# A change to a kernel

A Trainium2 kernel in raw Bass. Each change is traced through the code before it is run; then its result is given, and at the end why.

## The inputs

The reference program's inputs, by name, type and shape:

~~~text
L0_attn_a_x: float32 [16, 256, 128]
L0_attn_a_rms_w: float32 [128]
L0_attn_a_in_W: float32 [128, 512]
L0_attn_a_in_b: float32 [512]
L0_attn_a_conv_w: float32 [256, 4]
L0_attn_a_conv_b: float32 [256]
L0_attn_a_A_log: float32 [256, 16]
L0_attn_a_dbc_W: float32 [256, 48]
L0_attn_a_dbc_b: float32 [48]
L0_attn_a_dup_W: float32 [16, 256]
L0_attn_a_dup_b: float32 [256]
L0_attn_a_out_W: float32 [256, 128]
L0_attn_a_out_b: float32 [128]
L0_attn_b_W_in: float32 [512, 128]
L0_attn_b_b_in: float32 [512]
L0_attn_b_W_out: float32 [128, 128]
L0_attn_b_b_out: float32 [128]
L0_ffn_gate_w: float32 [16, 128]
L0_ffn_expert_bias: float32 [16]
L0_ffn_w_gate: float32 [16, 128, 128]
L0_ffn_w_up: float32 [16, 128, 128]
L0_ffn_w_down: float32 [16, 128, 128]
L0_ffn_shared_gate_w: float32 [128, 128]
L0_ffn_shared_up_w: float32 [128, 128]
L0_ffn_shared_down_w: float32 [128, 128]
~~~

## The kernel

This version passes the check below. Parts that the changes do not touch are left out, as marked.

~~~python
import concourse.bass as bass
from concourse import mybir
from contextlib import ExitStack
FP32 = mybir.dt.float32
FP16 = mybir.dt.float16
ALU = mybir.AluOpType
ACT = mybir.ActivationFunctionType
AX = mybir.AxisListType
P = 128
NB, T, DM = 16, 256, 128
TT = T // P
NT = NB * TT
DI, NS, DTR, KC = 256, 16, 16, 4
DC = DI // P
# ... lines 15 to 25 left out
class Chain:
    def __init__(self, eng, sem):
        self.eng, self.sem, self.n = eng, sem, 0
    def link(self, ins):
        self.n += 1
        ins.then_inc(self.sem, 1)
        self.eng.wait_ge(self.sem, self.n)
    def end(self):
        if self.n:
            self.eng.sem_inc(self.sem, -self.n)
        self.n = 0
def take(eng, sem, n=1):
    eng.wait_ge(sem, n)
    eng.sem_inc(sem, -n)
class Lagged:
    def __init__(self, eng, sem, lag, n, which=None):
        self.eng, self.sem, self.lag, self.n = eng, sem, lag, n
# ... lines 43 to 47 left out
    def wait(self, k, first=False):
# ... lines 49 to 51 left out
    def end(self, first, last):
        if not last:
            self.eng.sem_inc(self.sem, -self.count(self.start(first), self.n - self.lag))
def mamba_layer(nc, sems, x_sb, w, ident, half):
    ctx = ExitStack()
    with ctx:
        def sb(name, shape, dt=FP32):
            return ctx.enter_context(nc.sbuf_tensor("m_" + name, shape, dt))
        def pb(name, dt=FP32, width=512):
            return ctx.enter_context(nc.psum_tensor("m_" + name, [P, width], dt))
        def sem(name):
            return sems.enter_context(nc.semaphore("m_" + name))
        in_w = sb("in_w", [P, 2 * DI])
        in_b = sb("in_b", [P, 2 * DC])
        rms_w = sb("rms_w", [P, 1])
        conv_w = sb("conv_w", [P, DC, KC])
        conv_b = sb("conv_b", [P, DC])
        neg_a = sb("neg_a", [P, DC, NS])
        dbc_w = sb("dbc_w", [P, DC, P])
        dbc_b = sb("dbc_b", [P, 1])
        dup_w = sb("dup_w", [3 * DTR + 1, DI])
        out_w = sb("out_w", [P, DC, DM])
        out_b = sb("out_b", [P, DM])
        pick = sb("pick", [96, 2 * NS, P], FP16)
        stats = sb("stats", [P, TT, 6])
        mv = sb("mv", [P, TT, 2])
        nrm = sb("nrm", [P, 4, TT])
        xn = sb("xn", [P, TT, DM])
        z = sb("z", [P, TT, DM])
        hT = sb("hT", [P, T])
        xpad = sb("xpad", [P, DC, KC - 1 + T])
        conv = sb("conv", [P, DC, T])
        xs = sb("xs", [P, DC, T])
        bcd = sb("bcd", [P, T])
        bc_hi = sb("bc_hi", [96, T], FP16)
        sp = sb("sp", [P, DC, T])
        gate = sb("gate", [P, 2, DC, T])
        delta = sb("delta", [P, 2, DC, T])
        dx = sb("dx", [P, 2, DC, T])
        bc = sb("bc", [96, 2, T], FP16)
        decay = sb("decay", [P, 4, 2, DC, T])
        h = sb("h", [P, 4, 2, DC, T])
        c_sb = sb("c_sb", [P, 2, 2 * T])
        hc = sb("hc", [P, 4, 2, DC, T])
        yg = sb("yg", [P, DC, T])
        b_ps = [pb("b_ps0"), pb("b_ps1")]
        c_ps = [pb("c_ps0"), pb("c_ps1")]
        y_ps = pb("y_ps")
        t0, t1, t2 = pb("t0"), pb("t1"), pb("t2")
        w_loaded = sem("w_loaded")
        w_ready = {e: sem("w_ready_" + e) for e in ("act", "dve", "pool", "pe")}
# ... lines 103 to 108 stand in the diff
        dup_ready, sp_ready, delta_ready = (sem(n) for n in ("dup_ready", "sp_ready", "delta_ready"))
        t2_free = sem("t2_free")
        b_ready, c_ready, decay_ready = sem("b_ready"), sem("c_ready"), sem("decay_ready")
        core_chain, hc_chain, c_chain = sem("core_chain"), sem("hc_chain"), sem("c_chain")
        b_free, c_free, decay_free, h_free, c_sb_free = (sem(n) for n in ("b_free", "c_free", "decay_free", "h_free", "c_sb_free"))
        h_ready, c_sb_ready = sem("h_ready"), sem("c_sb_ready")
        hc_dve, hc_pool = sem("hc_dve"), sem("hc_pool")
        y_ready, yg_ready, o_ready = sem("y_ready"), sem("yg_ready"), sem("o_ready")
        PAIRS = NS // 2
        LAG = 2
        POOL_PAIRS = (1, 2, 3, 4, 6, 7)
        DVE_PAIRS = tuple(m for m in range(PAIRS) if m not in POOL_PAIRS)
        NORM_AFTER, RES_AFTER = 2, 6
        def c_place(m):
            return POOL_PAIRS.index(m) % 2
# ... lines 124 to 129 stand in the diff
            with eng.Fori(0, NB // 2 - 2) as i:
                body(i * 2 + 1, 1)
                body(i * 2 + 2, 0)
            body(NB - 3, (NB - 3) % 2)
            body(NB - 2, (NB - 2) % 2, ahead=False)
            body(NB - 1, (NB - 1) % 2, ahead=False, last=True)
            epilogue()
        block = ctx.enter_context(nc.Block())
        @block.sync
        def _(sp_eng):
            for dst, src in LOADS:
                sp_eng.dma_start(dst[:], src).then_inc(w_loaded, 16)
            sp_eng.dma_start(dup_w[2 * DTR:3 * DTR + 1, :], w["dup_w"]).then_inc(w_loaded, 16)
            sp_eng.wait_ge(w_loaded, 16 * (len(LOADS) + 1))
            for s in w_ready.values():
                sp_eng.sem_inc(s, 1)
        @block.gpsimd
        def _(pool):
            chain = Chain(pool, pool_chain)
            chain.link(nc.gpsimd.memset(pick[:], 0.0))
            nc.gpsimd.memset(bc[:], 0.0)
            nc.gpsimd.memset(xpad[:, :, 0:KC - 1], 0.0)
            chain.link(nc.gpsimd.memset(decay[:, :, :, :, 0:1], 0.0))
            for base in (0, -64):
                chain.link(nc.gpsimd.affine_select(out=pick[:], in_=pick[:], compare_op=ALU.not_equal, fill=1.0,
                                                   base=base, pattern=[[-1, 2 * NS], [0, P]], channel_multiplier=1))
            chain.end()
            pool.wait_ge(w_ready["pool"], 1)
            for s in setup_done.values():
                pool.sem_inc(s, 1)
            def norm():
                c = Chain(pool, pool_chain)
                take(pool, stats_ready)
                c.link(nc.gpsimd.tensor_scalar(nrm[:, 1, :], mv[:, :, 1], LN_EPS, 1.0, ALU.add, ALU.mult))
                c.link(nc.gpsimd.tensor_tensor(nrm[:, 0, :], nrm[:, 1, :], half[:, 0:TT], ALU.pow))
                c.link(nc.gpsimd.tensor_tensor(nrm[:, 1, :], nrm[:, 0, :], nrm[:, 0, :], ALU.mult))
                c.link(nc.gpsimd.tensor_tensor(nrm[:, 1, :], nrm[:, 1, :], mv[:, :, 1], ALU.mult))
                c.link(nc.gpsimd.tensor_scalar(nrm[:, 1, :], nrm[:, 1, :], RMS_EPS, 1.0, ALU.add, ALU.mult))
                c.link(nc.gpsimd.tensor_tensor(nrm[:, 2, :], nrm[:, 1, :], half[:, 0:TT], ALU.pow))
                nc.gpsimd.tensor_tensor(nrm[:, 3, :], nrm[:, 2, :], nrm[:, 0, :], ALU.mult).then_inc(norm_ready, 1)
                c.end()
            def residual(b):
                c = Chain(pool, pool_chain)
# ... lines 173 to 187 stand in the diff
                        ins = nc.gpsimd.tensor_tensor(hc[:, m % 4, :, c], h[:, m % 4, :, c],
                                                      c_sb[:, c_place(m)].rearrange("p (n t) -> p n t", n=2), ALU.mult)
                    ins.then_inc(hc_chain, 1)
                    pool.wait_ge(hc_chain, n + 1)
                    pool.sem_inc(hc_pool, 1)
                    pool.sem_inc(h_free, 1)
# ... lines 194 to 199 stand in the diff
                c_copied.end(first, last)
                pool.sem_inc(hc_chain, -len(POOL_PAIRS))
            batches(pool, body, prologue, lambda: None)
        @block.tensor
        def _(pe):
            pe.wait_ge(w_ready["pe"], 1)
            pe.wait_ge(setup_done["pe"], 1)
            pe.sem_inc(t2_free, 1)
            inputs_made = Lagged(pe, b_free, 1, PAIRS)
            c_copied = Lagged(pe, c_free, 1, PAIRS, POOL_PAIRS)
            products = {"dve": Lagged(pe, hc_dve, LAG, PAIRS, DVE_PAIRS), "pool": Lagged(pe, hc_pool, LAG, PAIRS, POOL_PAIRS)}
            def transpose_z():
                take(pe, z_ready)
                for tt in range(TT):
                    ins = nc.tensor.transpose(t0[:, tt * P:(tt + 1) * P], z[:, tt], ident[:])
                ins.then_inc(zT_ready, 1)
            def project_in():
                take(pe, hT_ready)
                for c in range(DC):
                    ins = nc.tensor.matmul(t1[:, c * T:(c + 1) * T], in_w[:, c * P:(c + 1) * P], hT[:], start=True, stop=True)
                ins.then_inc(x1_ready, 1)
                for c in range(DC):
                    ins = nc.tensor.matmul(t0[:, c * T:(c + 1) * T], in_w[:, (DC + c) * P:(DC + c + 1) * P], hT[:], start=True, stop=True)
                ins.then_inc(g_ready, 1)
            def project_dbc():
                take(pe, xs_ready)
                for c in range(DC):
                    ins = nc.tensor.matmul(t1[:, 0:T], dbc_w[:, c], xs[:, c], start=(c == 0), stop=(c == DC - 1))
                ins.then_inc(dbc_ready, 1)
            def project_delta():
                take(pe, bcd_ready)
                take(pe, t2_free)
                for c in range(DC):
                    ins = nc.tensor.matmul(t2[:, c * T:(c + 1) * T], dup_w[2 * DTR:3 * DTR + 1, c * P:(c + 1) * P],
                                           bcd[2 * DTR:3 * DTR + 1, :], start=True, stop=True)
                ins.then_inc(dup_ready, 1)
            def project_out():
                take(pe, t2_free)
                for tt in range(TT):
                    for c in range(DC):
                        ins = nc.tensor.matmul(t2[:, tt * DM:(tt + 1) * DM], yg[:, c, tt * P:(tt + 1) * P], out_w[:, c],
                                               start=(c == 0), stop=(c == DC - 1))
                ins.then_inc(o_ready, 1)
            def spread(m, p):
                for n in range(2):
                    ins = nc.tensor.matmul(c_ps[m % 2][:, n * T:(n + 1) * T], pick[:, NS + 2 * m + n], bc[:, p], start=True, stop=True)
                if m in POOL_PAIRS:
                    ins.then_inc(c_ready, 1)
                for n in range(2):
                    ins = nc.tensor.matmul(b_ps[m % 2][:, n * T:(n + 1) * T], pick[:, 2 * m + n], bc[:, p], start=True, stop=True)
# ... lines 250 to 257 left out
            def add_states(m):
                for n in range(2):
                    ins = nc.tensor.matmul(y_ps[:], ident[:], hc[:, m % 4, n].rearrange("p c t -> p (c t)"),
                                           start=(m == 0 and n == 0), stop=(m == PAIRS - 1 and n == 1))
                if m == PAIRS - 1:
                    ins.then_inc(y_ready, 1)
            def prologue():
# ... lines 265 to 270 left out
                take(pe, bc_ready)
                spread(0, 0)
            def body(b, p, first=False, ahead=True, last=False):
                for m in range(PAIRS):
                    if m < PAIRS - 1 or not last:
                        wait_banks(m - 1, first)
                    if m == PAIRS - 1 and not last:
                        take(pe, bc_ready)
                        spread(0, 1 - p)
                    elif m < PAIRS - 1:
# ... lines 281 to 283 left out
                    if m >= LAG or not first:
                        wait_products(m - LAG, first)
                        add_states((m - LAG) % PAIRS)
# ... lines 287 to 292 left out
                    if m == 6 and ahead:
                        transpose_z()
                    if m == 7 and ahead:
                        project_in()
                inputs_made.end(first, last)
                c_copied.end(first, last)
                products["dve"].end(first, last)
                products["pool"].end(first, last)
            def epilogue():
                for m in range(PAIRS - LAG, PAIRS):
# ... lines 303 to 308 left out
        def _(act):
            act.wait_ge(w_ready["act"], 1)
            act.wait_ge(setup_done["act"], 1)
            chain = Chain(act, act_chain)
# ... lines 313 to 315 left out
            chain.end()
# ... lines 317 to 324 left out
            def silus(p):
# ... lines 326 to 329 left out
                for c in range(DC):
                    ins = nc.scalar.activation(xs[:, c], conv[:, c], ACT.Silu, bias=conv_b[:, c:c + 1])
                ins.then_inc(xs_ready, 1)
                nc.scalar.preload_act_table_set("natural_log_exp_and_others")
            def read_dbc(p):
                take(act, dbc_ready)
                nc.scalar.activation(bcd[:], t1[:, 0:T], ACT.Identity, bias=dbc_b[:, 0:1]).then_inc(bcd_ready, 1)
                nc.scalar.activation(bc[0:2 * NS, p], t1[0:2 * NS, 0:T], ACT.Identity, bias=dbc_b[0:2 * NS, 0:1])
                nc.scalar.activation(bc_hi[64:96], t1[64:96, 0:T], ACT.Identity, bias=dbc_b[64:96, 0:1]).then_inc(bc_hi_ready, 1)
            def softplus():
                c = Chain(act, act_chain)
# ... lines 341 to 345 left out
                c.end()
            scanned = Lagged(act, decay_free, 3, PAIRS)
            spreads = Lagged(act, c_ready, 0, PAIRS, POOL_PAIRS)
            c_sb_read = Lagged(act, c_sb_free, PAIRS - 1 - POOL_PAIRS[-3], PAIRS, POOL_PAIRS)
            def decays(m, p):
                for n in range(2):
                    for c in range(DC):
                        ins = nc.scalar.activation(decay[:, m % 4, n, c, 1:T], delta[:, p, c, 1:T], ACT.Exp,
# ... lines 354 to 356 left out
                nc.scalar.activation(c_sb[:, c_place(m)], c_ps[m % 2][:], ACT.Copy).then_inc(c_chain, 1)
                act.wait_ge(c_chain, n)
                act.sem_inc(c_sb_ready, 1)
                act.sem_inc(c_free, 1)
            def prologue():
                scale_hT()
                pad_x()
                silus(0)
                read_dbc(0)
                softplus()
                scale_hT()
                take(act, delta_ready)
                decays(0, 0)
            def body(b, p, first=False, ahead=True, last=False):
                for m in range(PAIRS):
                    if m < PAIRS - 1 or not last:
                        scanned.wait(m - 3, first)
                    if m == PAIRS - 1 and not last:
                        take(act, delta_ready)
                        decays(0, 1 - p)
                    elif m < PAIRS - 1:
                        decays(m + 1, p)
                    if m + 1 in POOL_PAIRS:
                        n = POOL_PAIRS.index(m + 1)
                        spreads.wait(m + 1, first)
                        c_sb_read.wait(POOL_PAIRS[n - 2] - (PAIRS if n < 2 else 0), first)
                        copy_c(m + 1, n + 1)
                    if not last:
                        if m == 0:
                            pad_x()
                        if m == 2:
                            silus(1 - p)
                        if m == 3:
                            read_dbc(1 - p)
                        if m == 5:
                            softplus()
                    if m == 6 and ahead:
                        scale_hT()
                scanned.end(first, last)
                spreads.end(first, last)
                c_sb_read.end(first, last)
                act.sem_inc(c_chain, -len(POOL_PAIRS))
            batches(act, body, prologue, lambda: None)
        @block.vector
        def _(dve):
            dve.wait_ge(w_ready["dve"], 1)
            dve.wait_ge(setup_done["dve"], 1)
# ... lines 404 to 410 stand in the diff
                ins.then_inc(stats_ready, 1)
                c.end()
            def normalise(b):
                take(dve, norm_ready)
                for tt in range(TT):
                    ins = nc.vector.tensor_scalar(z[:, tt], x_sb[:, bass.ds(b * TT + tt, 1), :].rearrange("p o d -> p (o d)"), mv[:, tt, 0:1], nrm[:, 3, tt:tt + 1], ALU.subtract, ALU.mult)
                ins.then_inc(z_ready, 1)
                for tt in range(TT):
                    ins = nc.vector.tensor_scalar(xn[:, tt], x_sb[:, bass.ds(b * TT + tt, 1), :].rearrange("p o d -> p (o d)"), mv[:, tt, 0:1], nrm[:, 0, tt:tt + 1], ALU.subtract, ALU.mult)
                ins.then_inc(xn_ready, 1)
            def convolve():
                c = Chain(dve, dve_chain)
                take(dve, xpad_ready)
                for ch in range(DC):
                    ins = nc.vector.tensor_scalar(conv[:, ch], xpad[:, ch, 0:T], conv_w[:, ch, 0:1], None, ALU.mult)
                for k in range(1, KC):
                    c.link(ins)
                    for ch in range(DC):
# ... lines 429 to 444 stand in the diff
                nc.vector.tensor_tensor(yg[:].rearrange("p c t -> p (c t)"), y_ps[:], gate[:, p].rearrange("p c t -> p (c t)"), ALU.mult).then_inc(yg_ready, 1)
            def update(b):
                take(dve, o_ready)
                take(dve, res_ready)
                own = x_sb[:, bass.ds(b * TT, TT), :]
                nc.vector.tensor_tensor(own, t2[:, 0:TT * DM].rearrange("p (a d) -> p a d", a=TT), own, ALU.add).then_inc(t2_free, 1)
            def inputs(m, p):
                out = h[:, m % 4]
                b4 = b_ps[m % 2][:].rearrange("p (n c t) -> p n c t", n=2, c=1).to_broadcast([P, 2, DC, T])
                d4 = dx[:, p].rearrange("p (n c) t -> p n c t", n=1).to_broadcast([P, 2, DC, T])
                nc.vector.tensor_tensor(out, b4, d4, ALU.mult).then_inc(core_chain, 1)
            states_read = Lagged(dve, h_free, 3, PAIRS, POOL_PAIRS)
            def flat(ap):
                return ap.rearrange("p n c t -> p (n c t)")
            def prologue():
# ... lines 460 to 469 stand in the diff
                done = 1
                for m in range(PAIRS):
                    if m == LAG and not first:
                        gate_y(1 - p)
                    if m == 1 and ahead:
# ... lines 475 to 482 stand in the diff
                        make_delta(1 - p)
                    if m == LAG + 1 and not first:
                        update(b - 1)
                    dve.wait_ge(core_chain, done)
                    dve.sem_inc(b_free, 1)
                    dve.wait_ge(decay_ready, m + 1)
                    nc.vector.tensor_tensor_scan(flat(h[:, m % 4]), flat(decay[:, m % 4]), flat(h[:, m % 4]), 0.0, ALU.mult, ALU.add).then_inc(core_chain, 1)
                    done += 1
                    scanned = done
# ... lines 492 to 497 stand in the diff
                    dve.sem_inc(decay_free, 1)
                    if m in POOL_PAIRS:
                        dve.sem_inc(h_ready, 1)
                    else:
                        c4 = c_ps[m % 2][:].rearrange("p (n c t) -> p n c t", n=2, c=1).to_broadcast([P, 2, DC, T])
                        nc.vector.tensor_tensor(hc[:, m % 4], h[:, m % 4], c4, ALU.mult).then_inc(hc_dve, 1)
                states_read.end(first, last)
                dve.sem_inc(decay_ready, -PAIRS)
                if not last:
                    dve.sem_inc(b_ready, -PAIRS)
                    dve.sem_inc(core_chain, 1 - done)
            def epilogue():
                gate_y((NB - 1) % 2)
                update(NB - 1)
            batches(dve, body, prologue, epilogue)
class ExpertWeights:
    def __init__(self, nc, ctx):
        def sb(name, shape, dt=FP16):
            return ctx.enter_context(nc.sbuf_tensor("ew_" + name, shape, dt))
        self.gate_up = [sb(f"gate_up{i}", [P, NE + 1, 2, P]) for i in range(2)]
        self.down = [sb(f"down{i}", [P, NE + 1, DM]) for i in range(2)]
        self.router = [sb(f"router{i}", [P, NE]) for i in range(2)]
        self.bias = sb("bias", [P, NE], FP32)
        self.pick = sb("pick", [4 * NE, NE, P])
def split_expert_weights(nc, ew, w):
    ctx = ExitStack()
    with ctx:
        def sb(name, shape):
            return ctx.enter_context(nc.sbuf_tensor("s_" + name, shape, FP32))
        raw = [sb("gate_up", [P, NE + 1, 2, P]), sb("down", [P, NE + 1, DM]), sb("router", [P, NE])]
        halves = [ew.gate_up, ew.down, ew.router]
        loaded = ctx.enter_context(nc.semaphore("s_loaded"))
        upper = ctx.enter_context(nc.semaphore("s_upper"))
        made = ctx.enter_context(nc.semaphore("s_made"))
        block = ctx.enter_context(nc.Block())
        @block.sync
        def _(sp):
            for dst, name in zip(raw, ("gate_up", "down", "router")):
                sp.dma_start(dst[:], w[name]).then_inc(loaded, 16)
            sp.dma_start(ew.bias[:], w["expert_bias"]).then_inc(loaded, 16)
            sp.wait_ge(loaded, 64)
        @block.scalar
        def _(act):
            act.wait_ge(loaded, 64)
            for src, dst in zip(raw, halves):
                nc.scalar.activation(dst[0][:], src[:], ACT.Copy).then_inc(upper, 1)
        @block.vector
        def _(dve):
            for n, (src, dst) in enumerate(zip(raw, halves)):
                dve.wait_ge(upper, n + 1)
                nc.vector.tensor_tensor(dst[1][:], src[:], dst[0][:], ALU.subtract)
# ... lines 549 to 555 left out
def expert_layer(nc, sems, layer, x_sb, ew, ident, half):
    ctx = ExitStack()
    with ctx:
        tag = f"e{layer}_"
        def sb(name, shape, dt=FP32):
            return ctx.enter_context(nc.sbuf_tensor(tag + name, shape, dt))
        def pb(name):
            return ctx.enter_context(nc.psum_tensor(tag + name, [P, 512], FP32))
        def sem(name):
            return sems.enter_context(nc.semaphore(tag + name))
        NTQ = QC // P
        STEPS = NE + 1
        RING = 4
        stats = sb("stats", [P, NTQ, 6])
        mv = sb("mv", [P, NTQ, 2])
        nrm = sb("nrm", [P, 2, NTQ])
        xn = sb("xn", [P, NTQ, DM])
# ... lines 573 to 591 left out
        pool_chain, dve_chain, core_chain = sem("pool_chain"), sem("dve_chain"), sem("core_chain")
        stats_ready, norm_ready, xn_ready, xT_ready = (sem(n) for n in ("stats_ready", "norm_ready", "xn_ready", "xT_ready"))
# ... lines 594 to 608 left out
        def tile(q, tt):
            return x_sb[:, bass.ds(q * NTQ + tt, 1), :].rearrange("p o d -> p (o d)")
        block = ctx.enter_context(nc.Block())
        @block.gpsimd
        def _(pool):
            nc.gpsimd.memset(comb[:], 0.0).then_inc(zeroed["dve"], 1)
            def norm():
                c = Chain(pool, pool_chain)
                take(pool, stats_ready)
                c.link(nc.gpsimd.tensor_scalar(nrm[:, 1], mv[:, :, 1], LN_EPS, 1.0, ALU.add, ALU.mult))
                nc.gpsimd.tensor_tensor(nrm[:, 0], nrm[:, 1], half[:, 0:NTQ], ALU.pow).then_inc(norm_ready, 1)
                c.end()
            def lower(e):
                pool.wait_ge(h_hi_ready, e + 1)
                k = place(e)
                nc.gpsimd.tensor_tensor(h_lo[:, k], h[:, k], h_hi[:, k], ALU.subtract).then_inc(h_lo_ready, 1)
            def body(q, p, first=False, last=False):
                for e in range(STEPS):
                    if e == 5 and not last:
                        norm()
                    lower(e)
                pool.sem_inc(h_hi_ready, -STEPS)
            chunks(pool, body, norm, lambda: None)
        @block.tensor
        def _(pe):
            def transpose_x():
                take(pe, xn_ready)
                for tt in range(NTQ):
                    ins = nc.tensor.transpose(t_ps[:, tt * P:(tt + 1) * P], xn[:, tt], ident[:])
                ins.then_inc(xT_ready, 1)
            def route(p):
                take(pe, x_ready)
                for tt in range(NTQ):
                    own = slice(tt * P, (tt + 1) * P)
                    for n, (a, r) in enumerate(((x_hi, 0), (x_hi, 1), (x_lo, 0))):
                        ins = nc.tensor.matmul(t_ps[:, tt * NE:(tt + 1) * NE], a[:, p, own], ew.router[r][:], start=(n == 0), stop=(n == 2))
# ... lines 645 to 755 left out
        def _(dve):
            take(dve, zeroed["dve"])
            def statistics(q):
                c = Chain(dve, dve_chain)
                for tt in range(NTQ):
                    ins = nc.vector.bn_stats(stats[:, tt], tile(q, tt))
                c.link(ins)
                for tt in range(NTQ):
                    ins = nc.vector.bn_aggr(mv[:, tt], stats[:, tt])
                ins.then_inc(stats_ready, 1)
                c.end()
            def normalise(q):
                take(dve, norm_ready)
                for tt in range(NTQ):
                    ins = nc.vector.tensor_scalar(xn[:, tt], tile(q, tt), mv[:, tt, 0:1], nrm[:, 0, tt:tt + 1], ALU.subtract, ALU.mult)
                ins.then_inc(xn_ready, 1)
            def lower_x(p):
                take(dve, x_hi_ready)
                nc.vector.tensor_tensor(x_lo[:, p], t_ps[:], x_hi[:, p], ALU.subtract).then_inc(x_ready, 1)
            def choose():
                c = Chain(dve, dve_chain)
                take(dve, th_ready)
                c.link(nc.vector.tensor_scalar(score[:], th[:], 1.0, 0.5, ALU.add, ALU.mult))
                c.link(nc.vector.tensor_tensor(sel[:], score[:], ew.bias[:].rearrange("p (o e) -> p o e", o=1).to_broadcast([P, NTQ, NE]), ALU.add))
# ... lines 780 to 785 left out
                c.link(nc.vector.scalar_tensor_tensor(chosen[:], left[:], TAKEN, score[:], ALU.is_equal, ALU.mult))
                c.link(nc.vector.tensor_reduce(total[:, 0], chosen[:], AX.X, ALU.add))
                c.link(nc.vector.reciprocal(total[:, 1], total[:, 0]))
                for k in range(2):
                    r = total[:, 1].rearrange("p (a o) -> p a o", o=1).to_broadcast([P, NTQ, NE])
                    ins = nc.vector.scalar_tensor_tensor(comb[:, :, 2 * k * NE:(2 * k + 1) * NE], chosen[:], ROUTE_SCALE, r, ALU.mult, ALU.mult)
                ins.then_inc(comb_ready, 1)
                c.end()
            def lower_c(p):
                take(dve, c_hi_ready)
                rows = slice(2 * NE, 4 * NE)
                nc.vector.tensor_tensor(cT[rows, p], t_ps[rows, :], c_hi[rows], ALU.subtract).then_inc(cT_ready, 1)
            def hidden(e, p):
# ... lines 799 to 801 left out
                if e == NE:
                    nc.vector.tensor_tensor(h[:, place(e)], s[:, bank], u_ps[bank][:], ALU.mult).then_inc(h_ready, 1)
                    return
                nc.vector.tensor_tensor(su[:, bank], s[:, bank], u_ps[bank][:], ALU.mult).then_inc(core_chain, 1)
                dve.wait_ge(core_chain, e + 1)
                nc.vector.tensor_tensor(h[:, place(e)], su[:, bank], c_ps[bank][:], ALU.mult).then_inc(h_ready, 1)
            def update(q):
                take(dve, o_ready)
                xs = x_sb[:, bass.ds(q * NTQ, NTQ), :]
                nc.vector.tensor_tensor(xs, t_ps[:].rearrange("p (a d) -> p a d", a=NTQ), xs, ALU.add)
            def prologue():
                statistics(0)
                normalise(0)
# ... lines 815 to 817 left out
            def body(q, p, first=False, last=False):
                for e in range(STEPS):
# ... lines 820 to 822 left out
                    if not last:
                        if e == 4:
                            statistics(q + 1)
                        if e == 6:
                            normalise(q + 1)
# ... lines 828 to 837 left out
def attention_layer(nc, sems, x_sb, w, ident, ident16, half):
    ctx = ExitStack()
    with ctx:
        def sb(name, shape, dt=FP32):
            return ctx.enter_context(nc.sbuf_tensor("a_" + name, shape, dt))
        def pb(name, width=512):
            return ctx.enter_context(nc.psum_tensor("a_" + name, [P, width], FP32))
        def sem(name):
            return sems.enter_context(nc.semaphore("a_" + name))
# ... lines 847 to 850 left out
        out_w = sb("out_w", [P, DM])
        out_b = sb("out_b", [P, DM])
        stats = sb("stats", [P, TT, 6])
        mv = sb("mv", [P, TT, 2])
        nrm = sb("nrm", [P, 4, TT])
        xn = sb("xn", [P, TT, DM])
        z = sb("z", [P, TT, DM])
        zT = sb("zT", [P, T])
        res = sb("res", [P, 2, TT, DM])
# ... lines 860 to 879 left out
        pool_chain, dve_chain, act_chain, d_chain = sem("pool_chain"), sem("dve_chain"), sem("act_chain"), sem("d_chain")
        stats_ready, norm_ready, z_ready, zT_ps_ready, zT_ready = (sem(n) for n in ("stats_ready", "norm_ready", "z_ready", "zT_ps_ready", "zT_ready"))
        p_ready, qkvg_ready, hi_ready, sq_ready, v_ready, res_ready = (sem(n) for n in ("p_ready", "qkvg_ready", "hi_ready", "sq_ready", "v_ready", "res_ready"))
# ... lines 883 to 894 left out
        def tile(b, tt):
            return x_sb[:, bass.ds(b * TT + tt, 1), :].rearrange("p o d -> p (o d)")
# ... lines 897 to 900 left out
        def _(sp):
            for dst, name in ((qkvg_w, "qkvg_w"), (qkvg_b, "qkvg_b"), (out_w, "attn_out_w"), (out_b, "attn_out_b")):
# ... lines 903 to 907 left out
        def _(pool):
            chain = Chain(pool, pool_chain)
# ... lines 910 to 914 left out
            chain.end()
# ... lines 916 to 918 left out
            def norm():
                c = Chain(pool, pool_chain)
                take(pool, stats_ready)
                c.link(nc.gpsimd.tensor_scalar(nrm[:, 1], mv[:, :, 1], LN_EPS, 1.0, ALU.add, ALU.mult))
                c.link(nc.gpsimd.tensor_tensor(nrm[:, 0], nrm[:, 1], half[:, 0:TT], ALU.pow))
                c.link(nc.gpsimd.tensor_tensor(nrm[:, 1], nrm[:, 0], nrm[:, 0], ALU.mult))
                c.link(nc.gpsimd.tensor_tensor(nrm[:, 1], nrm[:, 1], mv[:, :, 1], ALU.mult))
                c.link(nc.gpsimd.tensor_scalar(nrm[:, 1], nrm[:, 1], LN_EPS, 1.0, ALU.add, ALU.mult))
                c.link(nc.gpsimd.tensor_tensor(nrm[:, 2], nrm[:, 1], half[:, 0:TT], ALU.pow))
                nc.gpsimd.tensor_tensor(nrm[:, 3], nrm[:, 2], nrm[:, 0], ALU.mult).then_inc(norm_ready, 1)
                c.end()
            def pack(b, p):
                c = Chain(pool, pool_chain)
                take(pool, qkvg_ready)
                for side in range(2):
                    ins = nc.gpsimd.tensor_scalar(qk[:, :, side, :, 0:DH], heads(p, side), 1.0, 1.0, ALU.mult, ALU.mult)
                ins.then_inc(hi_ready, 1)
                for side, at in ((0, 2 * DH), (1, DH)):
                    nc.gpsimd.tensor_scalar(qk[:, :, side, :, at:at + DH], heads(p, side), 1.0, 1.0, ALU.mult, ALU.mult)
                qk_cols = qkvg[:, p, :, 0:2 * W]
                nc.gpsimd.tensor_tensor(square[:], qk_cols, qk_cols, ALU.mult).then_inc(sq_ready, 1)
                nc.gpsimd.tensor_scalar(v[:, p, :, :, 0:DH], heads(p, 2), 1.0, 1.0, ALU.mult, ALU.mult).then_inc(v_ready, 1)
                c.link(nc.gpsimd.tensor_tensor(res[:, p], x_sb[:, bass.ds(b * TT, TT), :], xn[:], ALU.add))
                for tt in range(TT):
                    ins = nc.gpsimd.tensor_tensor(res[:, p, tt], res[:, p, tt], out_b[:], ALU.add)
                ins.then_inc(res_ready, 1)
                c.end()
            def prologue():
                norm()
                pack(0, 0)
            def body(b, p, first=False, last=False):
                if not last:
                    norm()
# ... lines 952 to 954 left out
        def _(pe):
# ... lines 956 to 958 left out
            def transpose_z():
                take(pe, z_ready)
# ... lines 961 to 1006 left out
            def project_out():
                take(pe, oT_ready)
                for tt in range(TT):
                    ins = nc.tensor.matmul(u_ps[:, 512 + tt * DM:512 + (tt + 1) * DM], oT[:, tt * P:(tt + 1) * P], out_w[:], start=True, stop=True)
# ... lines 1011 to 1066 left out
        def _(dve):
# ... lines 1068 to 1070 left out
            def statistics(b):
                c = Chain(dve, dve_chain)
                for tt in range(TT):
                    ins = nc.vector.bn_stats(stats[:, tt], tile(b, tt))
                c.link(ins)
                for tt in range(TT):
                    ins = nc.vector.bn_aggr(mv[:, tt], stats[:, tt])
                ins.then_inc(stats_ready, 1)
                c.end()
            def normalise(b):
                take(dve, norm_ready)
                for out, k in ((xn, 0), (z, 3)):
                    for tt in range(TT):
                        ins = nc.vector.tensor_scalar(out[:, tt], tile(b, tt), mv[:, tt, 0:1], nrm[:, k, tt:tt + 1], ALU.subtract, ALU.mult)
                ins.then_inc(z_ready, 1)
# ... lines 1086 to 1088 left out
            def read_qkvg(p):
                for tt in range(TT):
                    dve.wait_ge(p_ready, tt + 1)
                    ins = nc.vector.tensor_tensor(qkvg[:, p, tt], t_ps[tt][:], qkvg_b[:], ALU.add)
                dve.sem_inc(p_ready, -TT)
                c = Chain(dve, dve_chain)
                c.link(ins)
                dve.sem_inc(qkvg_ready, 1)
                c.end()
            def split_qk(p):
                c = Chain(dve, dve_chain)
                take(dve, hi_ready)
                for side, at in ((0, DH), (1, 2 * DH)):
                    nc.vector.tensor_tensor(qk[:, :, side, :, at:at + DH], heads(p, side), qk[:, :, side, :, 0:DH], ALU.subtract)
                take(dve, sq_ready)
                c.link(nc.vector.tensor_reduce(norms[:, 0], square[:].rearrange("p a (h d) -> p a h d", d=DH), AX.X, ALU.add))
                c.link(nc.vector.tensor_scalar(norms[:, 1], norms[:, 0], -0.5, None, ALU.mult))
# ... lines 1106 to 1108 left out
                for side, at in ((0, 24), (1, 26)):
                    ins = nc.vector.tensor_tensor(qk[:, :, side, :, at + 1], norms[:, 1, :, side * NH:(side + 1) * NH], qk[:, :, side, :, at], ALU.subtract)
                ins.then_inc(qk_ready, 1)
                c.end()
# ... lines 1113 to 1118 left out
            def distances(p):
                for h in range(NH + 1):
                    if h < NH:
                        dve.wait_ge(s_ready, h + 1)
                        nc.vector.tensor_scalar(d[:, p, h], s_ps[h % 2][:], -2.0, 0.0, ALU.mult, ALU.max).then_inc(d_chain, 1)
# ... lines 1124 to 1135 left out
            def norm_and_gate(p):
                c = Chain(dve, dve_chain)
# ... lines 1138 to 1140 left out
                c.link(nc.vector.tensor_scalar(den[:, 0], u[:, :, :, DH], SHEP_EPS, None, ALU.add))
                c.link(nc.vector.reciprocal(den[:, 1], den[:, 0]))
                c.link(nc.vector.tensor_tensor(oh, u[:, :, :, 0:DH], den[:, 1].rearrange("p a (h o) -> p a h o", o=1).to_broadcast([P, TT, NH, DH]), ALU.mult))
                nc.vector.tensor_tensor(oh, oh, heads(p, 3), ALU.mult).then_inc(o_ready, 1)
                c.end()
# ... lines 1146 to 1148 left out
            def update(b, p):
                take(dve, y_ready)
                take(dve, res_ready)
                nc.vector.tensor_tensor(x_sb[:, bass.ds(b * TT, TT), :], u_ps[:, 512:512 + TT * DM].rearrange("p (a d) -> p a d", a=TT), res[:, p], ALU.add)
            def prologue():
                statistics(0)
                normalise(0)
# ... lines 1156 to 1160 left out
            def body(b, p, first=False, last=False):
# ... lines 1162 to 1165 left out
                if not last:
                    normalise(b + 1)
# ... lines 1168 to 1185 left out
def program(nc, x, w, out, layers=("mamba", "experts", "attention", "experts")):
    ctx = ExitStack()
    sems = ctx
    with ctx:
        x_sb = ctx.enter_context(nc.sbuf_tensor("x_sb", [P, NT, DM], FP32))
# ... lines 1191 to 1195 left out
        with nc.Block() as block:
            @block.sync
            def _(sp):
                sp.dma_start(x_sb[:], x.rearrange("b (n p) d -> p (b n) d", p=P)).then_inc(x_loaded, 16)
# ... lines 1200 to 1211 left out
        for n, layer in enumerate(layers):
            if layer == "mamba":
                mamba_layer(nc, sems, x_sb, w, ident, half)
            if layer == "experts":
                expert_layer(nc, sems, n, x_sb, ew, ident, half)
            if layer == "attention":
                attention_layer(nc, sems, x_sb, w, ident, ident16, half)
        stored = ctx.enter_context(nc.semaphore("stored"))
        with nc.Block() as block:
            @block.sync
            def _(sp):
                sp.dma_start(out.rearrange("b (n p) d -> p (b n) d", p=P), x_sb[:]).then_inc(stored, 16)
                sp.wait_ge(stored, 16)
def layout(v):
# ... lines 1226 to 1232 left out
    def spread(m, one):
        bc, dl = m[..., DTR:], m[..., :DTR]
        zero = np.zeros((*m.shape[:-1], 16), m.dtype)
        return np.concatenate([bc, dl, zero[..., :1] + one, zero[..., 1:], bc, zero, zero], -1)
    def rows(m):
        return np.repeat(m.reshape(1, -1), P, 0)
    w = {
# ... lines 1240 to 1243 left out
        "out_w": chunks(a["out_W"]), "out_b": rows(a["out_b"]),
# ... lines 1245 to 1250 left out
    q = b["W_in"].reshape(NH, 4, DH, DM).transpose(1, 0, 2, 3).reshape(4 * NH * DH, DM)
# ... lines 1252 to 1268 left out
~~~

## The check

Each version is built for the chip and then run in the instruction-level simulator with its race detector on. The run must end, and the outputs must be finite and agree with the reference within bounds. A version can fail by a data race, a semaphore race, a deadlock, NaN or inf, wrong values, a read of memory that it has not written, or a refusal by the build. The simulator fills memory that was never written with NaN and refuses most reads of bytes that still belong to an earlier tile. The race detector takes semaphore waits and drains, with what follows from them, as order. Queue order serves between TensorE's matmuls and transposes, except in the row-tile case below; on another engine it does not order a compute instruction's write after an earlier compute instruction's read, whatever the distance. It also counts as data races, when nothing orders them, two engines on one PSUM bank and 32-partition quadrant, reads included; two matmuls from different row tiles of one tiling mode into one bank and quadrant; and two Pool instructions in which different Q7 cores both read or both write the same 16 partitions, the cores being counted from each operand's start partition. A wait on an engine's compute instruction covers its earlier compute instructions. Most reads of SBUF or PSUM bytes last written under another tensor's name are refused, padding included.

## Change 1, to the kernel above

~~~diff
--- before.py
+++ after.py
@@ -103,6 +103,7 @@
         setup_done = {e: sem("setup_done_" + e) for e in ("act", "dve", "pe")}
         pool_chain, dve_chain, act_chain = sem("pool_chain"), sem("dve_chain"), sem("act_chain")
         stats_ready, norm_ready, xn_ready, res_ready = (sem(n) for n in ("stats_ready", "norm_ready", "xn_ready", "res_ready"))
+        delta_made, dx_ready = sem("delta_made"), sem("dx_ready")
         z_ready, zT_ready, hT_ready = sem("z_ready"), sem("zT_ready"), sem("hT_ready")
         x1_ready, g_ready, xpad_ready, conv_ready, xs_ready = (sem(n) for n in ("x1_ready", "g_ready", "xpad_ready", "conv_ready", "xs_ready"))
         dbc_ready, bcd_ready, bc_hi_ready, bc_ready = (sem(n) for n in ("dbc_ready", "bcd_ready", "bc_hi_ready", "bc_ready"))
@@ -124,6 +125,8 @@
         LOADS = [(in_w, w["in_w"]), (in_b, w["in_b"]), (rms_w, w["rms_w"]), (conv_w, w["conv_w"]),
                  (conv_b, w["conv_b"]), (neg_a, w["a_log"]), (dbc_w, w["dbc_w"]), (dbc_b, w["dbc_b"]),
                  (out_w, w["out_w"]), (out_b, w["out_b"])]
+        def tile(b, tt):
+            return x_sb[:, bass.ds(b * TT + tt, 1), :].rearrange("p o d -> p (o d)")
         def batches(eng, body, prologue, epilogue):
             prologue()
             body(0, 0, first=True)
@@ -173,15 +176,30 @@
                 take(pool, xn_ready)
                 own = x_sb[:, bass.ds(b * TT, TT), :]
                 c.link(nc.gpsimd.tensor_tensor(own, own, xn[:], ALU.add))
-                nc.gpsimd.tensor_tensor(own, own, out_b[:].rearrange("p (o d) -> p o d", o=1).to_broadcast([P, TT, DM]), ALU.add).then_inc(res_ready, 1)
-                c.end()
+                c.link(nc.gpsimd.tensor_tensor(own, own, out_b[:].rearrange("p (o d) -> p o d", o=1).to_broadcast([P, TT, DM]), ALU.add))
+                c.end()
+                pool.sem_inc(res_ready, 1)
+            def split_bc(p):
+                take(pool, bc_hi_ready)
+                c = Chain(pool, pool_chain)
+                c.link(nc.gpsimd.tensor_tensor(bc[64:96, p], bcd[64:96], bc_hi[64:96], ALU.subtract))
+                c.end()
+                pool.sem_inc(bc_ready, 1)
+            def make_dx(p):
+                take(pool, delta_made)
+                nc.gpsimd.tensor_tensor(dx[:, p], delta[:, p], xs[:], ALU.mult).then_inc(dx_ready, 1)
             def prologue():
                 for b in range(2):
                     norm()
                     residual(b)
+                    if b == 0:
+                        split_bc(0)
+                        make_dx(0)
             states, c_copied = Lagged(pool, h_ready, 0, PAIRS, POOL_PAIRS), Lagged(pool, c_sb_ready, 0, PAIRS, POOL_PAIRS)
             def body(b, p, first=False, ahead=True, last=False):
                 for n, m in enumerate(POOL_PAIRS):
+                    if m == 6 and not last:
+                        make_dx(1 - p)
                     c_copied.wait(m, first)
                     states.wait(m, first)
                     for c in range(DC):
@@ -194,6 +212,8 @@
                     pool.sem_inc(c_sb_free, 1)
                     if m == NORM_AFTER and ahead:
                         norm()
+                    if m == 4 and not last:
+                        split_bc(1 - p)
                     if m == RES_AFTER and ahead:
                         residual(b + 2)
                 states.end(first, last)
@@ -404,7 +424,7 @@
             def statistics(b):
                 c = Chain(dve, dve_chain)
                 for tt in range(TT):
-                    ins = nc.vector.bn_stats(stats[:, tt], x_sb[:, bass.ds(b * TT + tt, 1), :].rearrange("p o d -> p (o d)"))
+                    ins = nc.vector.bn_stats(stats[:, tt], tile(b, tt))
                 c.link(ins)
                 for tt in range(TT):
                     ins = nc.vector.bn_aggr(mv[:, tt], stats[:, tt])
@@ -429,16 +449,13 @@
                         ins = nc.vector.scalar_tensor_tensor(conv[:, ch], xpad[:, ch, k:k + T], conv_w[:, ch, k:k + 1], conv[:, ch], ALU.mult, ALU.add)
                 ins.then_inc(conv_ready, 1)
                 c.end()
-            def split_bc(p):
-                take(dve, bc_hi_ready)
-                nc.vector.tensor_tensor(bc[64:96, p], bcd[64:96], bc_hi[64:96], ALU.subtract).then_inc(bc_ready, 1)
             def make_delta(p):
                 c = Chain(dve, dve_chain)
                 take(dve, sp_ready)
                 c.link(nc.vector.scalar_tensor_tensor(delta[:, p].rearrange("p c t -> p (c t)"), t2[:], 0.0, sp[:].rearrange("p c t -> p (c t)"), ALU.max, ALU.add))
                 dve.sem_inc(t2_free, 1)
                 dve.sem_inc(delta_ready, 1)
-                c.link(nc.vector.tensor_tensor(dx[:, p], delta[:, p], xs[:], ALU.mult))
+                dve.sem_inc(delta_made, 1)
                 c.end()
             def gate_y(p):
                 take(dve, y_ready)
@@ -460,10 +477,10 @@
                 statistics(0)
                 normalise(0)
                 convolve()
-                split_bc(0)
                 make_delta(0)
                 statistics(1)
                 normalise(1)
+                take(dve, dx_ready)
                 take(dve, b_ready)
                 inputs(0, 0)
             def body(b, p, first=False, ahead=True, last=False):
@@ -475,8 +492,6 @@
                         statistics(b + 2)
                     if m == 2 and not last:
                         convolve()
-                    if m == 4 and not last:
-                        split_bc(1 - p)
                     if m == 5 and ahead:
                         normalise(b + 2)
                     if m == 6 and not last:
@@ -492,6 +507,8 @@
                     if m < PAIRS - 1 or not last:
                         dve.wait_ge(b_ready, m + 1)
                         states_read.wait(m - 3, first)
+                        if m == PAIRS - 1:
+                            take(dve, dx_ready)
                         inputs((m + 1) % PAIRS, p if m < PAIRS - 1 else 1 - p)
                         done += 1
                     dve.wait_ge(core_chain, scanned)
~~~

### Trace

1. Hunks in order.
- Semaphores `delta_made`, `dx_ready` are added.
- A helper `tile` is added in `mamba_layer`.
- `residual` links its second add and raises `res_ready` with `pool.sem_inc`.
- `split_bc` (bc, bcd, bc_hi, `bc_hi_ready`, `bc_ready`) is now on Pool; `make_dx` (dx, delta, xs) is new there.
- The Pool prologue runs both after `residual(0)`; the Pool body runs `make_dx(1 - p)` before pair 6 and `split_bc(1 - p)` after pair 4.
- `statistics` uses `tile`.
- DVE loses `split_bc` and the dx multiply, and raises `delta_made`.
- DVE takes `dx_ready` in the prologue and at m=7.

2. Operands. `split_bc` takes SBUF rows 64:96 of an FP32 and an FP16 tensor into FP16, each [32, 256]. `make_dx` takes three [128, 2, 256] FP32 views. Neither touches PSUM, which the Trainium skill denies to GpSimd. `tile(b, tt)` is the old expression verbatim. No buffer grows.

3. Is everything written before Pool reads it in `split_bc`? ACT issues bcd with `bcd_ready`, then bc rows 0:32, then bc_hi with `.then_inc(bc_hi_ready, 1)`. The wait on the last covers the earlier two. Pool links its subtract, then raises `bc_ready`, so PE's `take(pe, bc_ready)` covers ACT's rows 0:32, Pool's rows 64:96 and the setup memset.

4. Q7 cores. Operands starting at partition 64 put cores 0 and 1 on partitions 64 to 95, which cores 4 and 5 serve in instructions starting at 0. Could such a neighbour be in flight?
- Prologue: in front is the second residual add, now `c.link`ed (chain 1, 2, then -2), whose wait also covers `norm`'s unlinked last multiply. Behind, `split_bc` waits on itself before `make_dx`.
- Body: at m=4, n=3, `pool.wait_ge(hc_chain, n + 1)` waits for 4. `norm` after pair 2 is covered by pair 3's wait. After `split_bc`, the link again precedes `make_dx(1 - p)`.
The Trainium skill says consecutive Pool instructions are no barrier between cores, while a semaphore wait on completion is; both sides have one. `make_dx` itself is unlinked, but its neighbours (`norm`, the hc multiply) start at partition 0, hence the same cores, and do not touch dx.

5. Does ACT rewrite bcd or bc_hi before Pool has read them? The next `read_dbc` takes `dbc_ready`, from `project_dbc` on PE in the next batch, after PE took `bc_ready`, which Pool raised after completion. Ordered. Pool's write to `bc[64:96, 1 - p]` against older `spread` reads: those matmuls precede `project_dbc` on PE, and `dbc_ready` leads through ACT and `bc_hi_ready` to Pool. Ordered.

6. dx. For b=0, `make_delta(1)` runs on DVE at m=6; its link waits, then `delta_made` goes to 1; Pool takes it and writes `dx[:, 1]`; its completion sets `dx_ready` to 1; DVE takes it at m=7 before `inputs(0, 1)`. For a middle batch b=5, the last readers of `dx[:, 0]` are batch 4's `inputs`, the final one being `inputs(7, 0)`. They precede `make_delta(0)` on DVE, and the wait in its link covers them before `delta_made`. At b=15 `last` removes both `make_dx` and the take; b=14 is `ahead=False` but not last, so both happen. One increment per take, 16 each with the prologue.

7. xs changed reader from DVE to Pool: can `silus` overwrite it early? RAW: Pool's `delta_made` follows DVE's `take(dve, sp_ready)`, and ACT's softplus comes after silus on ACT. WAR: silus in b+1 at m=2 consumes the convolution that DVE finishes after taking `dx_ready` at m=7 of b. The lines of `silus` holding its wait are left out, but it must read conv after `conv_ready`, the increment that `convolve` makes. In the prologue, `take(dve, dx_ready)` precedes body 0's `convolve` likewise. delta's rewrite two batches later also follows `dx_ready`.

8. What did DVE's removed `bc_hi_ready` wait protect? It ordered DVE, and what DVE released, after ACT's reads of t1. `make_delta` still takes `sp_ready`, raised later on ACT, so the same order follows. PE's later `project_in` into t1 takes `hT_ready`, which `scale_hT` raises after `read_dbc` on ACT. Nothing is left exposed. xn: `normalise(1)` takes the second `norm_ready`, which follows `residual(0)` on Pool.

9. Prologue deadlock? Pool blocks in `split_bc(0)` until ACT's `read_dbc(0)`, which depends on x_sb statistics, `norm`, convolution and PE: Pool's own part, `norm()`, is already done. `make_dx(0)` needs DVE's `make_delta(0)`, which needs softplus only. DVE then runs `statistics(1)`, Pool runs `norm()`, DVE `normalise(1)`, then finds `dx_ready` at 1. No loop.

10. Body deadlock? Before blocking on `bc_hi_ready` after pair 4, Pool has raised `hc_pool`, `h_free` and `c_sb_free` for pair 4. ACT's `read_dbc` at its m=3 follows `copy_c(4)`, whose slot needs pair 2. PE's call site of `project_dbc` is left out; however, the old DVE blocked on the same semaphore at m=4 before scan 4, so that path could not need scan 4, and Pool now stalls even later. `make_dx` before pair 6 needs DVE's m=6 `make_delta`; by then DVE asks at most `states_read.wait(3)`, at m=6. At m=7 it asks pair 4 and `dx_ready`, both behind Pool only on earlier work; the h_ready for pair 6 was raised at DVE m=6. No cycle.

11. Semaphore order. `delta_made` is decremented before `make_dx` issues, and `dx_ready` then reaches DVE before its next increment. `dx_ready`'s decrement precedes the next `delta_made`, hence the next increment. `bc_hi_ready`'s decrement reaches ACT through `bc_ready` and PE before the next raise. `res_ready` still has one increment per residual, now after completion, so `update` sees finished x_sb rows.

12. Weighing. The riskiest access is Pool's offset-64 subtract between full-height Pool work, and a completion wait on both sides closes it. The moved read of xs is closed by `take(dve, dx_ready)`. No fault was found; the forecast is a pass, with the left-out PE lines the remaining doubt.

Verdict before the run: it passes the check (chance of passing: 88 in 100).

### Result

The version passed the check.

## Why change 1 passed

A near version failed with a data race:

~~~text
RaceCondition: Serialization hazard (Pool instruction with Q7 core 4 reading SBUF partitions 64-79 then Pool instruction with Q7 core 0 reading SBUF partitions 64-79): the earlier instruction is Pool instruction #33 and engine Pool is only synchronized with Pool instructions through #32 when the current instruction issues; two Q7 cores both reading, or both writing, the same 16 SBUF partitions at the same time can corrupt data and hang the Pool engine (seen on trn2 hardware). Make the Pool engine wait for the earlier instruction's completion before it issues the current one.
Earlier instruction:
[cut]
~~~

From that version to this one (the hunks that bear on the fault; 7 others are left out):

~~~diff
--- before.py
+++ after.py
@@ -169,21 +170,20 @@
                 c.link(nc.gpsimd.tensor_scalar(nrm[:, 1, :], nrm[:, 1, :], RMS_EPS, 1.0, ALU.add, ALU.mult))
                 c.link(nc.gpsimd.tensor_tensor(nrm[:, 2, :], nrm[:, 1, :], half[:, 0:TT], ALU.pow))
-                c.link(nc.gpsimd.tensor_tensor(nrm[:, 3, :], nrm[:, 2, :], nrm[:, 0, :], ALU.mult))
-                for tt in range(TT):
-                    ins = nc.gpsimd.tensor_scalar(z[:, tt], tile(b, tt), mv[:, tt, 0:1], nrm[:, 3, tt:tt + 1], ALU.subtract, ALU.mult)
-                ins.then_inc(z_ready, 1)
-                for tt in range(TT):
-                    ins = nc.gpsimd.tensor_scalar(xn[:, tt], tile(b, tt), mv[:, tt, 0:1], nrm[:, 0, tt:tt + 1], ALU.subtract, ALU.mult)
-                c.link(ins)
+                nc.gpsimd.tensor_tensor(nrm[:, 3, :], nrm[:, 2, :], nrm[:, 0, :], ALU.mult).then_inc(norm_ready, 1)
                 c.end()
             def residual(b):
                 c = Chain(pool, pool_chain)
+                take(pool, xn_ready)
                 own = x_sb[:, bass.ds(b * TT, TT), :]
                 c.link(nc.gpsimd.tensor_tensor(own, own, xn[:], ALU.add))
-                nc.gpsimd.tensor_tensor(own, own, out_b[:].rearrange("p (o d) -> p o d", o=1).to_broadcast([P, TT, DM]), ALU.add).then_inc(res_ready, 1)
-                c.end()
+                c.link(nc.gpsimd.tensor_tensor(own, own, out_b[:].rearrange("p (o d) -> p o d", o=1).to_broadcast([P, TT, DM]), ALU.add))
+                c.end()
+                pool.sem_inc(res_ready, 1)
             def split_bc(p):
                 take(pool, bc_hi_ready)
-                nc.gpsimd.tensor_tensor(bc[64:96, p], bcd[64:96], bc_hi[64:96], ALU.subtract).then_inc(bc_ready, 1)
+                c = Chain(pool, pool_chain)
+                c.link(nc.gpsimd.tensor_tensor(bc[64:96, p], bcd[64:96], bc_hi[64:96], ALU.subtract))
+                c.end()
+                pool.sem_inc(bc_ready, 1)
             def make_dx(p):
                 take(pool, delta_made)
~~~

The easiest break is the Q7 overlap around the moved subtract. `split_bc` reads and writes rows 64:96, so counted from its start partition, cores 0 and 1 serve partitions that cores 4 and 5 serve in the full-height Pool work around it. The message states the deciding rule: Pool must wait for the earlier instruction's completion. The Trainium skill's GPSIMD page agrees that consecutive Pool instructions are no barrier between cores.

In the near version `residual` ended in a bare `.then_inc(res_ready, 1)`. `c.end()` only subtracts, so nothing waited for that add before `split_bc(0)` issued; its `take(pool, bc_hi_ready)` waits on ACT's work. The message shows core 4 then core 0 reading partitions 64-79, with Pool synchronized through #32 but not #33. Likely #32 is the linked first add and #33 the unlinked `out_b` add; the text of the pair is cut.

Here `c.link` on that add supplies the wait, and `c.link` on the subtract protects `make_dx(0)`, the next full-height work; an unlinked subtract there was not run by itself. In the body, `pool.wait_ge(hc_chain, n + 1)` comes just before `split_bc(1 - p)`. The kernel before the change had the same unlinked add safely, because none of its printed Pool compute instructions starts at partition 64.

On a chip. No chip run of this version is shown, and a pass in the simulator leaves that open.

The trace in hindsight. Step 4 decided it: it names cores 0 and 1 against 4 and 5, the linked residual add in front and the subtract's own wait behind; the near run shows the first of these to matter, and the second follows from the same rule. Recounted: `POOL_PAIRS.index(4)` is 3, so the wait is for 4; `make_dx` runs once in the prologue and in bodies 0 to 14, 16 in all. Steps 5, 7, 8, 10 and 11 lean partly on left-out lines: the call site of `project_dbc`, the wait in `silus`, and the increments in `softplus` and `scale_hT`. The simulator pass settles those doubts for the checker only.

To carry over. When a Pool instruction on operands starting at partition 64 is moved in among full-height Pool work, check that a completion wait, beyond a bare increment, stands on the instruction before it and on itself before the next one.
